# A change to a kernel

A Trainium2 kernel in raw Bass. Each change is traced through the code before it is run; then its result is given, and at the end why.

## The inputs

The reference program's inputs, by name, type and shape:

~~~text
x: float32 [3125, 256]
src: int32 [100000]
dst: int32 [100000]
edge_attr_32: float32 [100000, 32]
edge_type_3: int32 [100000]
L0_gnn_W_layer: float32 [256, 256]
L0_gnn_b_layer: float32 [256]
L0_gnn_w_a1: float32 [1, 256]
L0_gnn_b_a1: float32 [1]
L0_gnn_w_a2: float32 [1, 256]
L0_gnn_b_a2: float32 [1]
L0_ffn_attention_mask: float32 [8, 1, 1, 256]
L0_ffn_wr: float32 [256, 1]
L0_ffn_br: float32 [1]
L0_ffn_w1: float32 [256, 1024]
L0_ffn_b1: float32 [1024]
L0_ffn_w2: float32 [1024, 256]
L0_ffn_b2: float32 [256]
L1_gnn_weights: float32 [3, 3, 256, 256]
L1_gnn_roots: float32 [3, 256, 256]
L1_gnn_biases: float32 [3, 256]
L1_gnn_edge_w: float32 [32, 256]
L1_gnn_edge_b: float32 [256]
L1_ffn_Wr: float32 [256, 8]
L1_ffn_br: float32 [8]
L1_ffn_W1: float32 [8, 256, 512]
L1_ffn_b1: float32 [8, 512]
L1_ffn_W2: float32 [8, 512, 256]
L1_ffn_b2: float32 [8, 256]
L1_ffn_gamma: float32 [256]
L1_ffn_beta: float32 [256]
~~~

## The kernel

This version passes the check below. Parts that the changes do not touch are left out, as marked.

~~~python
import math
from contextlib import ExitStack
import concourse.bass as bass
from concourse import mybir
FP32 = mybir.dt.float32
BF16 = mybir.dt.bfloat16
FP16 = mybir.dt.float16
INT32 = mybir.dt.int32
UINT16 = mybir.dt.uint16
ALU = mybir.AluOpType
ACT = mybir.ActivationFunctionType
X_AXIS = mybir.AxisListType.X
ds = bass.ds
P = 128
N = 3125
D = 256
NT = -(-N // P)
# ... lines 18 to 20 left out
EP, EC = 125, 800
R = 3
F_ATTR = 32
LAYERS = 3
# ... lines 25 to 28 left out
BKT_A, BKT_B = NT, R * NT
def slots_tiles(buckets):
    return -(-((E + buckets * (P - 1)) // P) // 8) * 8
TA, TB = slots_tiles(BKT_A), slots_tiles(BKT_B)
QB = TB // 4
# ... lines 34 to 42 left out
assert TB // 4 % TURN == 6
# ... lines 44 to 47 left out
READY = [-(-((i + 1) * TB // NT) // 4) for i in range(NT)]
HC = D + 2
AC = D + 1
def build(nc, t, out):
    ctx = ExitStack()
    with ctx:
# ... lines 54 to 56 left out
        def S(name):
            if name not in sems:
                sems[name] = ctx.enter_context(nc.semaphore(name))
            return sems[name]
        def turns(h):
            return (TB // 4 - h + TURN - 1) // TURN
        def landed_before(l, h):
            return 64 * ((TA // 4 - h + 7) // 8) + l * 64 * ((TB // 4 - h + XG - 1) // XG)
# ... lines 65 to 93 left out
        x_sb = x_mem.rearrange("p (t d) -> p t d", d=D)
# ... lines 95 to 98 left out
        acc_mem = sb("acc_mem", [P, (BKT_B + 1) * AC])
        acc = acc_mem.rearrange("p (w c) -> p w c", c=AC)
# ... lines 101 to 106 left out
        winpB = sb("winpB", [1, TB // 4], INT32)
        ordp = sb("ordp", [1, 4 * NT], INT32)
        z_mem = sb("z_mem", [P, 5500])
        def z(lo, n, dt=FP32):
            assert lo + n <= 5500
            v = z_mem[:, lo:lo + n]
# ... lines 113 to 117 left out
        ident_b = sb("ident_b", [P, P], BF16)
        tri_b = sb("tri_b", [P, P], BF16)
# ... lines 120 to 122 left out
        vecs = sb("vecs", [P, 4, D])
# ... lines 124 to 131 left out
        base_r = acc_mem[:, o:o + EC]; o += EC
        base_p = [acc_mem[:, o + k * EC // 2:o + (k + 1) * EC // 2].bitcast(BF16) for k in range(3)]; o += 3 * EC // 2
        loA = acc_mem[:EP, o:o + EC // 2].bitcast(FP16); o += EC // 2
        iotaT = acc_mem[:, o:o + TB]; o += TB
        iota_h = acc_mem[:, o:o + TA // 2].bitcast(FP16); o += TA // 2
        winge = acc_mem[:, o:o + TB]; o += TB
        winbc = acc_mem[:, o:o + TB]; o += TB
        fill = acc_mem[:, o:o + 8 * RW]; o += 8 * RW
        pick = acc_mem[:EP, o:o + 80].bitcast(BF16); o += 80
        slotf = acc_mem[:EP, 0:EC]
        lone = acc_mem[:EP, 0:AHEAD * 256].bitcast(FP16).rearrange("p (h k s) -> p h k s", h=AHEAD, k=4)
        lput = acc_mem[:EP, AHEAD * 256:AHEAD * 768].bitcast(FP16).rearrange("p (h k v s) -> p h k v s", h=AHEAD, k=4, v=2)
        acc_end = (BKT_B + 1) * AC
        EREC = acc_end - 80 * RW - 2 * 640
        assert o <= EREC, o
        erec = acc_mem[:, EREC:EREC + 80 * RW].rearrange("p (h c w) -> p h c w", h=4, c=20)
        attr_in = acc_mem[:EP, EREC + 80 * RW:acc_end].rearrange("p (h c f) -> p h c f", h=2, f=F_ATTR)
        late_mem = [sort_mem[:, 7 * EC // 2 + k * 20 * RW:7 * EC // 2 + (k + 1) * 20 * RW] for k in range(4)]
        late_mem += [z(1650, 20 * RW), sb("late_rec", [P, 20 * RW])]
        late_recs = [m_.rearrange("p (c w) -> p c w", w=RW) for m_ in late_mem]
        held = xnt_mem[:, 0:BKT_A * EC // 2].bitcast(BF16).rearrange("p (b c) -> p b c", b=BKT_A)
        kringL = z(2460, 768, BF16).rearrange("p (k c) -> p k c", k=4)
        prodL = [z(3228 + k * 384, 384)[:EP] for k in range(2)]
        slotgL = z(3996, 20)[:EP]
        slot_i, row_i = (z(4016 + k * 20, 20, INT32)[:EP] for k in range(2))
        banks = ctx.enter_context(nc.psum_tensor("banks", [P, 8 * 512], FP32))[:]
# ... lines 158 to 163 stand in the diff
        recI = xn_mem[:, 0:TA].bitcast(INT32)
        recS = xn_mem[:, TA:TA + TA // 2].bitcast(BF16)
        padv = xn_mem[:, 2 * TA + TA // 2 + 4:3 * TA + TA // 2 + 4]
        assert AHEAD * 768 + 4 * TA <= 8 * EC
        tone = [m_.bitcast(FP16).rearrange("p (k t) -> p k t", k=4) for m_ in
                [xn_mem[:EP, h * 2 * TA:(h + 1) * 2 * TA] for h in range(2)] +
                [acc_mem[:EP, AHEAD * 768 + h * 2 * TA:AHEAD * 768 + (h + 1) * 2 * TA] for h in range(2)]]
        o = 4 * TA
        o += TA
        tx = xn_mem[:, o:o + TA]; o += TA
        winA = xn_mem[0:1, o:o + TA].bitcast(INT32); o += TA
        assert o <= NT * D
        htab = xt_mem[:, 0:NT * HC].rearrange("p (t c) -> p t c", c=HC)
        wl = z(32, 2 * D).rearrange("p (k d) -> p k d", k=2)
        xtr = z(544, 2 * D).rearrange("p (h c) -> p h c", h=2)
        dots = z(1056, 5 * D).rearrange("p (t d) -> p t d", d=D)
        tbl = z(32, 2 * TA).rearrange("p (t c) -> p t c", c=2)
        fm = z(4060, 160).rearrange("p (h n) -> p h n", h=2)
        o = 0
        seg1 = xt_mem[:, o:o + 3 * 512].bitcast(BF16).rearrange("p (h k s) -> p h k s", h=3, k=8); o += 3 * 512
        vsel = xt_mem[:, o:o + 1024].rearrange("p (k s) -> p k s", k=8); o += 1024
        segw = xt_mem[:, o:o + 1024].rearrange("p (k s) -> p k s", k=8); o += 1024
        onet = xt_mem[:, o:o + 2 * 1024].rearrange("p (h k s) -> p h k s", h=2, k=8); o += 2 * 1024
        assert o <= NT * HC
        winhot = z(4240, TA)
        a1t = z(5050, P)
        pay = acc_mem[:, (BKT_A + 1) * AC:(BKT_A + 1) * AC + 32 * HC].rearrange("p (h k c) -> p h k c", h=4, k=8)
        assert (BKT_A + 1) * AC + 32 * HC <= EREC
# ... lines 192 to 218 left out
        lw = xt_mem[:, 0:LAYERS * 8 * D].rearrange("p (l m d) -> p l m d", l=LAYERS, m=8)
# ... lines 220 to 223 left out
        oneh = z(1024, 1024).rearrange("p (h k s) -> p h k s", h=2, k=4)
        msg = z(2048, 8 * AC).rearrange("p (h k c) -> p h k c", h=2, k=4)
# ... lines 226 to 233 left out
        winB = sort_mem[0:1, 16 * D:16 * D + TB].bitcast(INT32)
# ... lines 235 to 238 left out
        turned = x_mem[:, 7 * D:11 * D]
# ... lines 240 to 244 left out
        biased = z(5000, D)
        gate = small[:, 0:64]
        wr_sb = small[:, 470:486].rearrange("p (k e) -> p k e", k=2)
        recB_d = dram("recB_d", [P * TB + 3 * EC, RW])
# ... lines 249 to 253 left out
        SORT_B = dict(nb=BKT_B, T=TB, key=keyB, n=0)
# ... lines 255 to 277 left out
        def _(sp):
            for dst, name in ((src_i, "src"), (dst_i, "dst"), (rel_i, "edge_type_3")):
                sp.dma_start(dst, t[name].rearrange("(p c) -> p c", c=EC)).then_inc(S("ids_loaded"), 16)
            def load_nodes():
                x_rows = t["x"][0:(NT - 1) * P, :].rearrange("(t p) d -> p t d", p=P)
                sp.wait_ge(S("x_zeroed"), 1)
                sp.dma_start(x_sb[:, 0:NT - 1, :], x_rows).then_inc(S("x_loaded"), 16)
                sp.dma_start(x_sb[0:LAST, NT - 1, :], t["x"][(NT - 1) * P:N, :]).then_inc(S("x_loaded"), 16)
                sp.dma_start(wl, t["W_layer_t"].rearrange("(k p) d -> p k d", p=P)).then_inc(S("att_w_loaded"), 16)
                for k, name in enumerate(("L0_gnn_b_layer", "L0_gnn_w_a1", "L0_gnn_w_a2")):
                    sp.dma_start(vecs[:, k, :], t[name].rearrange("(a d) -> a d", a=1).broadcast_to([P, D]))\
                        .then_inc(S("att_w_loaded"), 16)
                for k, name in enumerate(("L0_gnn_b_a1", "L0_gnn_b_a2")):
                    sp.dma_start(small[:, 320 + k:321 + k], t[name].rearrange("(a d) -> a d", a=1).broadcast_to([P, 1]))\
# ... lines 292 to 294 left out
            rows8 = recB_d[0:P * TB, :].rearrange("(p q t) c -> p q (t c)", p=P, t=8)
            for q in range(0, TB // 8, 27):
                n = min(27, TB // 8 - q)
                sp.dma_start(rows8[:, q:q + n, :], fill.rearrange("p (a c) -> p a c", a=1).broadcast_to([P, n, 8 * RW]))\
# ... lines 299 to 305 left out
            def load_rows(i):
                for h in range(2):
                    if i:
                        sp.wait_ge(S("rankedB"), 4 * i + 2 * h - 2)
                    rows = baseB_d[:, (2 * i + h) * 10 * BKT_B:(2 * i + h + 1) * 10 * BKT_B].rearrange("s (k c) -> s k c", k=2)
                    sp.dma_start(kringL[EP:, 2 * h:2 * h + 2, :5 * BKT_B], rows).then_inc(S(f"row{h}"), 16)
# ... lines 312 to 326 left out
            sp.dma_start(be_f, t["L1_gnn_edge_b"].rearrange("(a d) -> a d", a=1).broadcast_to([P, D]))\
# ... lines 328 to 332 left out
            for t0 in range(0, NT, 5):
                sp.wait_ge(S("x2_group"), t0 // 5 + 1)
                sp.dma_start(x2_d[t0 * P:(t0 + 5) * P, :].rearrange("(t p) d -> p t d", p=P), x_sb[:, t0:t0 + 5, :])\
# ... lines 336 to 338 left out
            recs = recB_d[0:P * TB, :].rearrange("(p t) w -> p (t w)", p=P)
# ... lines 340 to 363 left out
            def node_rows(rows, i):
                tt = sp.value_load(ordp[0:1, 4 * i:4 * i + 1], min_val=0, max_val=NT - 1)
                return rows.rearrange("(t p) d -> t p d", p=P)[ds(tt, 1), :, :].rearrange("t p d -> p (t d)")
# ... lines 367 to 391 left out
            for l in range(LAYERS):
                for r in range(R):
                    sp.dma_start(lw[:, l, 2 * r:2 * r + 2, :], t["L1_gnn_weights"][l, r].rearrange("(k p) d -> p k d", p=P))\
                        .then_inc(S("layer_w_loaded"), 16)
                sp.dma_start(lw[:, l, 6:8, :], t["L1_gnn_roots"][l].rearrange("(k p) d -> p k d", p=P))\
                    .then_inc(S("layer_w_loaded"), 16)
            sp.dma_start(vecs[:, 0:LAYERS, :], t["L1_gnn_biases"].rearrange("(a l) d -> a l d", a=1).broadcast_to([P, LAYERS, D]))\
# ... lines 399 to 423 left out
            for k, name in ((2, "L1_ffn_gamma"), (3, "L1_ffn_beta")):
                sp.dma_start(vecs[:, k, :], t[name].rearrange("(a d) -> a d", a=1).broadcast_to([P, D]))\
                    .then_inc(S("norm_w_loaded"), 16)
            sp.wait_ge(S("chosen"), 1)
            for c in range(2):
# ... lines 429 to 435 left out
                sp.dma_start(vecs[:, c, :], t["L1_ffn_b2"][ds(e, 1), :].broadcast_to([P, D])).then_inc(S("moe_w_loaded"), 16)
# ... lines 437 to 449 left out
        def _(pool):
            g = nc.gpsimd
            g.memset(x_sb[:, NT - 1, :], 0.0).then_inc(S("x_zeroed"), 1)
# ... lines 453 to 467 left out
            g.memset(tri_b, 1.0).then_inc(S("p_const"), 1)
            g.iota(iotaT, pattern=[[1, TB]], base=0, channel_multiplier=0,
                   allow_small_or_imprecise_dtypes=True).then_inc(S("p_const"), 1)
            g.memset(zeros, 0.0).then_inc(S("p_const"), 1)
            g.iota(addrB, pattern=[[1, EC]], base=P * TB - EP * EC, channel_multiplier=EC).then_inc(S("p_const"), 1)
# ... lines 473 to 476 left out
            pool.wait_ge(S("filled"), 16 * -(-(TB // 8) // 27))
# ... lines 478 to 501 left out
            for l in range(LAYERS):
# ... lines 503 to 523 left out
                looped(pool, TB // 4 // TURN, gather_x)
                gather_x(TB // 4 // TURN, TB // 4 % TURN)
        @block.scalar
        def _(act):
# ... lines 528 to 613 left out
            def turn_all(n, lo=0, hi=NT):
                for tt in range(lo, hi):
                    act.wait_ge(S("xn_all"), n * NT + tt + 1)
                    a.activation(xt[:, :, tt * P:(tt + 1) * P], bank[tt % 2][:, :D].rearrange("p (k n) -> p k n", k=2), ACT.Copy)\
                        .then_inc(S("xt_copied"), 1)
# ... lines 619 to 636 left out
            act.dma_start(vecs[:, 0, :], t["wr_mod"].rearrange("(a d) -> a d", a=1).broadcast_to([P, D]))\
                .then_inc(S("mod_v_loaded"), 16)
            act.dma_start(vecs[:, 1, :], t["L0_ffn_b2"].rearrange("(a d) -> a d", a=1).broadcast_to([P, D]))\
                .then_inc(S("mod_v_loaded"), 16)
            act.dma_start(br_sb, t["L0_ffn_br"].rearrange("(a d) -> a d", a=1).broadcast_to([P, 1]))\
                .then_inc(S("mod_v_loaded"), 16)
            sqrt_of_var(2)
            turn_all(0)
            act.wait_ge(S("mod_w_loaded"), 48)
            hidden(0, ACT.Gelu_apprx_tanh)
            def clear_windows(w, n):
                a.activation(acc_mem[:, w * AC:(w + n) * AC], zero.broadcast_to([P, n * AC]), ACT.Copy)\
                    .then_inc(S("acc_cleared"), 1)
            act.wait_ge(S("x2_ready"), 1)
            for i in range(NT):
                if R * i * AC <= EREC < R * (i + 1) * AC:
# ... lines 653 to 658 left out
            for l in range(LAYERS):
# ... lines 660 to 665 left out
                def relu(Q, h):
                    for j in range(2):
                        act.wait_ge(S("multiplied"), l * 2 * QB + 2 * Q + j + 1)
                        mm = msg[:, h % 2, 2 * j:2 * j + 2, :D]
                        a.activation(mm, mm, ACT.Relu).then_inc(S("msg_ready"), 1)
                def flatten(i):
                    n = l * NT + i
                    act.wait_ge(S("flushed_b"), l * TB + min(TB, 4 * READY[i]))
# ... lines 674 to 677 left out
                    for r in range(R):
                        last = a.activation(flat[:, r, :], acc[:, R * i + r, :D], ACT.Copy,
                                            scale=inv[:, R * i + r:R * i + r + 1])
                    last.then_inc(S("flat_ready"), 1)
                def keep_flat_turned(i, b):
                    n = l * NT + i
                    act.wait_ge(S("flat_turned"), 2 * n + b + 1)
                    if n:
                        act.wait_ge(S("applied"), n)
                    a.activation(turned[:, b * 512:(b + 1) * 512], bank[7], ACT.Copy).then_inc(S("turn_copied"), 1)
                if l == 0:
                    for q in range(5):
                        pack_attr(q, q, 0)
                for Q in range(QB + 6):
                    if Q < QB:
                        relu(Q, Q % TURN)
                    if l == 0 and Q + 5 < QB:
                        pack_attr(Q + 5, (Q + 5) % TURN, (Q + 5) // TURN)
                    for i in range(NT):
                        if Q == step_of(i, 1):
                            flatten(i)
                        if Q == step_of(i, 2) and l < LAYERS - 1:
                            act.wait_ge(S("flat_ready"), l * NT + i + 1)
                            clear_windows(R * i, R)
                        if Q == step_of(i, 3):
                            keep_flat_turned(i, 0)
                        if Q == step_of(i, 5):
                            keep_flat_turned(i, 1)
            sqrt_of_var(3)
            def gate_exponent(n):
# ... lines 708 to 718 stand in the diff
        def _(pe):
            m = nc.tensor
            pe.wait_ge(S("p_const"), FILL_MADE)
            def count_masks(s):
                nb, n_ = s["nb"], s["n"]
                before = n_ * BKT_B
                if n_:
                    pe.wait_ge(S("counts_read"), 1)
                for b in range(nb):
                    pe.wait_ge(S("onehot"), before + b + 1)
                    for half in range(2):
                        last = m.matmul(bank[half][:nb, :EC // 2], pick[:, 79 - b:79 - b + nb],
                                        mask_slot(b)[:, half * (EC // 2):(half + 1) * (EC // 2)], start=b == 0, stop=b == nb - 1)
                    last.then_inc(S("counted"), 1)
            def find_bases(s):
                nb, n_ = s["nb"], s["n"]
                pe.wait_ge(S("const_ready"), 1)
                pe.wait_ge(S("tiles_ready"), n_ + 1)
                earlier = tri[:nb, :nb]
                if n_ == 0:
                    earlier = before_
                    pe.wait_ge(S("order_step"), 1)
                    m.matmul(bank[5][:nb, 64:64 + nb], ones[:nb, :nb], weighed, start=True, stop=True)
                    m.matmul(bank[5][:nb, 160:161], weighed, ones[:nb, 0:1], start=True, stop=True).then_inc(S("order_pe"), 1)
                    pe.wait_ge(S("order_step"), 2)
                    m.matmul(bank[2][:nb, 2:3], earlier, ones[:nb, 0:1], start=True, stop=True)
                m.matmul(bank[2][:nb, 0:1], earlier, small[:nb, 1:2], start=True, stop=True).then_inc(S("tilesum"), 1)
                if n_ == 0:
                    pe.wait_ge(S("basecol_ready"), 1)
                    for k in range(8):
                        last = m.transpose(bank[3][:100, k * nb:(k + 1) * nb] if k * nb + nb <= 512 else
                                           bank[4][:100, (k * nb - 450):(k * nb - 450) + nb],
                                           cum[:nb, k * 100:(k + 1) * 100], ident[:nb, :nb])
                    last.then_inc(S("base_turned"), 1)
                pe.wait_ge(S("winge_ready"), n_ + 1)
                for lo in (0, 512):
                    n = min(512, s["T"] - lo)
                    last = m.matmul(bank[5 + lo // 512][:, :n], ones[:nb, :], winge[:nb, lo:lo + n], start=True, stop=True)
                last.then_inc(S("win_summed"), 1)
# ... lines 758 to 761 left out
            def rank_late(g):
# ... lines 763 to 768 left out
                m.matmul(late_bank(g), tri_b[:, :EP], hot_late(g), start=True, stop=True).then_inc(S("rankedB"), 1)
# ... lines 770 to 781 left out
            for n in range(2 * BKT_A):
                if n >= 4:
                    pe.wait_ge(S("rank_masked"), n - 3)
                m.matmul(rank_bank(n), tri_b[:, :EP], held[:, n // 2, half_row(n)], start=True, stop=True).then_inc(S("ranked"), 1)
# ... lines 786 to 790 left out
            def turn_xn(tt):
                if due(tt - 1):
                    pe.wait_ge(S("xn_turn_copied"), tt - 1)
                for k in range(2):
                    last = m.transpose(bank[4 + 3 * (tt % 2)][:, k * P:(k + 1) * P], xn[:, tt, k * P:(k + 1) * P], ident)
                last.then_inc(S("xn_turned"), 1)
            turn_xn(0)
            for tt in range(NT):
# ... lines 799 to 803 left out
                for k in range(2):
                    last = m.matmul(bank[2 + tt % 2][:, :D], xtr[:, tt % 2, k * P:(k + 1) * P], wl[:, k, :],
                                    start=(k == 0), stop=(k == 1))
                last.then_inc(S("h_made"), 1)
# ... lines 808 to 816 left out
            for b in range(2):
                n = min(512, TA - 512 * b)
                last = m.matmul(bank[6 + b][:, :n], a1t[:BKT_A, :], winhot[:BKT_A, 512 * b:512 * b + n], start=True, stop=True)
            last.then_inc(S("head_pe"), 1)
            def put_columns(Q, h):
                for k in range(4):
                    pe.wait_ge(S("tiles_hot"), 4 * Q + k + 1)
                    pe.wait_ge(S("values_put"), 8 * Q + 2 * k + 2)
                    for v in range(2):
                        for b in range(2):
                            n = min(512, TA - 512 * b)
                            last = m.matmul(bank[2 * v + b][:, :n], lput[:, h, k, v, :], tone[h][:, k, 512 * b:512 * b + n],
                                            start=Q == 0 and k == 0, stop=Q == EC // 4 - 1 and k == 3)
                    last.then_inc(S("column_put"), 1)
# ... lines 831 to 834 left out
            def turn_v(o, j):
# ... lines 836 to 838 left out
                for k in range(4):
                    last = m.transpose(bank[j][:, k * P:(k + 1) * P], vsel[:, 4 * j + k, :], ident)
                last.then_inc(S("v_turned"), 1)
            def turn_onehot(o):
# ... lines 843 to 845 left out
                for k in range(8):
                    last = m.transpose(turned_ps[:, k * P:(k + 1) * P], seg1[:, o % 3, k, :], ident_b)
                last.then_inc(S("oneh_turned"), 1)
            def look_up(o):
# ... lines 850 to 853 left out
                for k in range(8):
                    last = m.matmul(bank[3][:, 2 * k:2 * k + 2], onet[:, o % 2, k, :], tbl[:, 8 * o + k, :], start=True, stop=True)
                last.then_inc(S("am_ready"), 1)
            def sum_rows(o, k):
                tile = 8 * o + k
                if tile >= 3:
                    pe.wait_ge(S("flushed"), tile - 2)
                pe.wait_ge(S("weighted"), tile + 1)
                m.matmul(bank[4 + tile % 3][:, :AC], segw[:, k, :], pay[:, o % 4, k, :AC], start=True, stop=True)\
                    .then_inc(S("att_summed"), 1)
            pe.wait_ge(S("recI_ready"), 2)
            for s_ in range(OCTS + 3):
                turns_, sums_ = 0 <= s_ - 1 < OCTS, 0 <= s_ - 2 < OCTS
                if s_ >= 3:
                    sum_rows(s_ - 3, 7)
                if turns_:
                    turn_v(s_ - 1, 0)
                    turn_v(s_ - 1, 1)
                if sums_:
                    for k in range(3):
                        sum_rows(s_ - 2, k)
                if turns_:
                    look_up(s_ - 1)
                if sums_:
                    sum_rows(s_ - 2, 3)
                if s_ < OCTS:
                    turn_onehot(s_)
                if sums_:
                    for k in range(4, 7):
                        sum_rows(s_ - 2, k)
# ... lines 884 to 891 stand in the diff
                    for k in range(2):
                        last = m.transpose(bank[tt % 2][:, k * P:(k + 1) * P], rows[:, tt, k * P:(k + 1) * P], ident)
                    last.then_inc(S("xn_all"), 1)
            def count_reached(step):
                if step > 9:
                    return
                pe.wait_ge(S("router_ready"), step + 1)
                if step < 8:
                    m.matmul(bank[7][:, 0:15], ones, reached, start=True, stop=True).then_inc(S("router_pe"), 1)
                elif step == 8:
                    m.matmul(bank[7][:, 0:NT], tri, equal, start=True, stop=True)
                    m.matmul(bank[7][:, 32:32 + NT], ones, equal, start=True, stop=True)
                    m.matmul(bank[7][:, 64:65], ones, digit, start=True, stop=True).then_inc(S("router_pe"), 1)
            def two_products(n, choose=None):
                def up(c, m_):
                    for j in range(8):
                        if choose and isinstance(c, int) and 0 < 8 * c + j <= 10:
                            choose(8 * c + j - 1)
                        if due(c * 8 + j - 3):
                            pe.wait_ge(S("hid_ready"), n * 56 + c * 8 + j - 3)
                        for k in range(2):
                            last = m.matmul(bank[j % 4][:, :m_], w1_sb[:, k, j * P:(j + 1) * P], xt[:, k, ds(c * 512, m_)],
                                            start=(k == 0), stop=(k == 1))
                        last.then_inc(S("up_done"), 1)
                def down(c, h, m_):
                    pe.wait_ge(S("hid_ready"), n * 56 + c * 8 + 8)
                    for q in range(m_ // P):
                        if due(c * 4 + q - 3):
                            pe.wait_ge(S("tok_added"), n * NT + c * 4 + q - 3)
                        for j in range(8):
                            last = m.matmul(bank[4 + q][:, :D], hid_sb[:, h, j, q * P:(q + 1) * P], w2_sb[:, j, :],
                                            start=(j == 0), stop=(j == 7))
                        last.then_inc(S("tok_done"), 1)
# ... lines 925 to 927 left out
                if n:
                    pe.wait_ge(S("moe_w_scaled"), 1)
                down(0, 0, 512)
                with pe.Fori(1, 3) as i:
                    up(2 * i, 512)
                    down(2 * i - 1, 1, 512)
                    up(2 * i + 1, 512)
                    down(2 * i, 0, 512)
                up(6, NP_ - 6 * 512)
                down(5, 1, 512)
                down(6, 0, NP_ - 6 * 512)
            turn_all(0, "xn2_ready", xn)
            pe.wait_ge(S("mod_w_loaded"), 48)
            two_products(0, choose=count_reached)
            for l in range(LAYERS):
                if l == 0:
                    pe.wait_ge(S("edge_w_ready"), 1)
                    pe.wait_ge(S("tok_added"), NT)
                def turn(Q, place):
                    pe.wait_ge(S("attr_packed"), Q + 1)
                    m.transpose(place, attc[:, Q % 2, :], ident).then_inc(S("rec_turned"), 1)
                def project(Q):
                    h = Q % TURN
                    if l == 0:
                        pe.wait_ge(S("attr_ready"), Q + 1)
                    else:
# ... lines 954 to 959 stand in the diff
                    for k in range(4):
                        rows = slice(32 * k, 32 * k + 32)
                        last = m.matmul(proj[:, k, :D], at[rows, h, :], we[rows, :], start=False, stop=True)
                    last.then_inc(S("projected"), 1)
                def sums(Q):
                    pe.wait_ge(S("seg_ready"), l * QB + Q + 1)
                    for k in range(4):
# ... lines 967 to 981 stand in the diff
                        pe.wait_ge(S("flat_ready"), n + 1)
                        if n:
                            pe.wait_ge(S("turn_copied"), 2 * n)
                            pe.wait_ge(S("biased"), n)
                    else:
                        pe.wait_ge(S("turn_copied"), 2 * n + 1)
                        pe.wait_ge(S(f"xw_loaded{i % 2}"), 16 * used_before(l, i) + 16)
                    for r in (2 * b, 2 * b + 1):
                        rows = flat[:, r, :] if r < R else xw[:, i % 2, :]
# ... lines 991 to 1004 stand in the diff
                        project(Q + 1)
                    if Q < QB:
# ... lines 1007 to 1020 stand in the diff
                last = m.matmul(bank[5][:, k:k + 1], ycol[0:1, 0, k * P:(k + 1) * P], ones[0:1, 0:1], start=True, stop=True)
            last.then_inc(S("rows_summed"), 1)
            pe.wait_ge(S("gate_w_loaded"), 32)
            pe.wait_ge(S("mean_ready"), 2)
# ... lines 1025 to 1031 stand in the diff
            two_products(1)
        @block.vector
        def _(dve):
            v = nc.vector
            st = Steps(dve, "dve_step")
            dve.wait_ge(S("p_const"), GRID_MADE - 2)
            st.did(v.tensor_copy(numbers, iota))
            st.did(v.tensor_scalar(ident, iota, iota_col, None, ALU.is_equal))
            st.did(v.tensor_scalar(ident_b, iota, iota_col, None, ALU.is_equal))
            st.did(v.tensor_scalar(tri, iota, iota_col, None, ALU.is_gt))
            v.tensor_scalar(tri_b[:EP, :], iota[:EP, :], iota_col[:EP], None, ALU.is_gt).then_inc(S("const_ready"), 1)
            dve.wait_ge(S("ids_loaded"), 48)
            st.did(v.tensor_single_scalar(hi_i, dst_i, 7, ALU.logical_shift_right))
            st.did(v.tensor_single_scalar(lo_i, dst_i, 127, ALU.bitwise_and))
            st.settle()
            st.run(v.scalar_tensor_tensor(keyB, hi_i, float(R), rel_i, ALU.mult, ALU.add))
            def make_items():
                st.did(v.tensor_copy(itemB[:, 0, :].bitcast(INT32), src_i))
                st.run(v.tensor_copy(itemB[:, 1, :], lo_i))
                dve.sem_inc(S("items_ready"), 1)
            def split_ids():
                dve.wait_ge(S("p_const"), ALL_MADE)
                st.did(v.tensor_single_scalar(hi_i, src_i, 7, ALU.logical_shift_right))
                st.did(v.tensor_single_scalar(lo_i, src_i, 127, ALU.bitwise_and))
                st.did(v.tensor_scalar(dstm, dst_i, float(-MID), None, ALU.add))
                st.settle()
                st.did(v.tensor_copy(keyA, hi_i))
# ... lines 1059 to 1071 left out
            def find_bases(s):
                nb, n_, T = s["nb"], s["n"], s["T"]
                before = n_ * BKT_B
                half = EC // 2
# ... lines 1076 to 1086 left out
                for b in range(2):
                    st.did(v.tensor_copy(cnt[:nb, b * half:(b + 1) * half], bank[b][:nb, :half]))
# ... lines 1089 to 1162 left out
            def late_onehot(g):
# ... lines 1164 to 1166 left out
                io = numbers[:EP, 0:BKT_B].rearrange("p (a b) -> p a b", a=1).broadcast_to([EP, 5, BKT_B])
                ky = keyB[:, g * 5:g * 5 + 5].rearrange("p (c a) -> p c a", a=1).broadcast_to([EP, 5, BKT_B])
# ... lines 1169 to 1180 left out
            def late_address(i):
# ... lines 1182 to 1185 left out
                v.scalar_tensor_tensor(addrB[:EP, i * 20:(i + 1) * 20], row_i, float(TB), slot_i, ALU.mult, ALU.add)\
# ... lines 1187 to 1204 left out
            def layer_norm(n, dst, done, src=x_sb, stats_made=False, group=NT):
# ... lines 1206 to 1222 left out
            def inverse_std(lo, hi):
                var, inverse = sd[:, lo:hi], rs[:, lo:hi]
                half = root[:, :hi - lo]
                st.settle()
                st.run(v.tensor_scalar(var, mv[:, lo:hi, 1], EPS, None, ALU.add))
                st.run(v.tensor_single_scalar(half.bitcast(INT32), var.bitcast(INT32), 1, ALU.logical_shift_right))
                st.run(v.tensor_scalar(inverse.bitcast(INT32), half.bitcast(INT32), -1.0, float(0x5f3759df), ALU.mult, ALU.add))
                for _ in range(4):
                    st.run(v.scalar_tensor_tensor(half, inverse, -0.5, inverse, ALU.mult, ALU.mult))
                    st.run(v.tensor_tensor(half, half, var, ALU.mult))
                    st.run(v.scalar_tensor_tensor(inverse, half, 1.5, inverse, ALU.add, ALU.mult))
            def normalize(dst, src, lo, hi):
                inverse_std(lo, hi)
                for tt in range(lo, hi):
# ... lines 1237 to 1263 left out
            def take_dots(tt):
                dve.wait_ge(S("h_read"), tt + 1)
                for c, dst in ((1, a1), (2, a2)):
                    st.did(v.scalar_tensor_tensor(dots[:, 2 * (tt % 2) + c - 1, :], htab[:, tt, :D], 1.0, vecs[:, c, :],
                                                  ALU.mult, ALU.mult, accum_out=dst[:, tt:tt + 1]))
            copy_turned_xn(0)
            for tt in range(NT):
# ... lines 1271 to 1277 left out
                v.tensor_tensor(htab[:, tt, :D], bank[2 + tt % 2][:, :D], vecs[:, 0, :], ALU.add).then_inc(S("h_read"), 1)
# ... lines 1279 to 1297 left out
            st.did(v.tensor_scalar(winA, winbc[0:1, :TA], float(AC), None, ALU.mult))
# ... lines 1299 to 1301 left out
            def hot_columns(Q, h):
                if Q >= AHEAD:
                    dve.wait_ge(S("column_put"), 4 * (Q - AHEAD) + 4)
                v.tensor_tensor(lone[:, h, :, :], numbers[:EP].rearrange("p (a s) -> p a s", a=1).broadcast_to([EP, 4, P]),
                                loA[:, 4 * Q:4 * Q + 4].rearrange("p (c a) -> p c a", a=1).broadcast_to([EP, 4, P]),
# ... lines 1307 to 1335 left out
            st.did(v.memset(acc_mem[:, :(BKT_A + 1) * AC], 0.0))
            st.settle()
            def one_hots(o):
                if o >= 3:
                    dve.wait_ge(S("weighted"), 8 * (o - 2))
                v.tensor_tensor(seg1[:, o % 3, :, :], numbers.rearrange("p (a s) -> p a s", a=1).broadcast_to([P, 8, P]),
                                recS[:, 8 * o:8 * o + 8].rearrange("p (c a) -> p c a", a=1).broadcast_to([P, 8, P]),
# ... lines 1343 to 1377 left out
            def offsets_A(q):
                return nc.values_load_multi_w_load_instructions(
                    winA[0:1, 4 * q:4 * q + 4], [mybir.EngineType.DVE], min_val=0, max_val=BKT_A * AC,
                    skip_runtime_bounds_check_because="the windows are clamped to the spare one as they are made")[1]
            def flush_A(o, k, wins):
# ... lines 1383 to 1386 left out
                a_ = acc_mem[:, ds(wins[k % 4], AC)]
                v.scalar_tensor_tensor(a_, a_, fm[:, o % 2, 72 + k:73 + k], bank[4 + tile % 3][:, :AC], ALU.mult, ALU.add)\
                    .then_inc(S("flushed"), 1)
            for s_ in range(OCTS + 3):
                turns_, sums_ = 0 <= s_ - 1 < OCTS, 0 <= s_ - 2 < OCTS
                late = [g for g in range(4 * RANKED_BESIDE, 4 * BODIES) if s_ in (late_step(g), late_step(g) + 1)]
                if s_ >= 3:
                    wins = offsets_A(2 * (s_ - 3) + 1)
                    flush_A(s_ - 3, 4, wins)
                    flush_A(s_ - 3, 5, wins)
                if turns_:
                    maxima(s_ - 1, 0)
                if s_ >= 3:
                    flush_A(s_ - 3, 6, wins)
                if turns_:
                    maxima(s_ - 1, 1)
                if s_ >= 3:
                    flush_A(s_ - 3, 7, wins)
                if turns_:
                    running_max(s_ - 1)
                if sums_:
                    wins = offsets_A(2 * (s_ - 2))
                    flush_A(s_ - 2, 0, wins)
                if turns_:
                    rescale(s_ - 1)
                if sums_:
                    flush_A(s_ - 2, 1, wins)
# ... lines 1414 to 1420 left out
                if sums_:
                    flush_A(s_ - 2, 2, wins)
# ... lines 1423 to 1430 left out
                if sums_:
                    flush_A(s_ - 2, 3, wins)
            def offsets(Q):
                return nc.values_load_multi_w_load_instructions(
                    winB[0:1, 4 * Q:4 * Q + 4], [mybir.EngineType.DVE], min_val=0, max_val=BKT_B * AC,
                    skip_runtime_bounds_check_because="the windows are clamped to the spare one as they are packed")[1]
            def flush(Q, k, wins, bank_, summed, flushed, off):
                if due(Q * 4 + k):
                    dve.wait_ge(flushed, off + Q * 4 + k)
                if k % 2 == 0:
                    dve.wait_ge(summed, off + Q * 4 + k + 2)
                a_ = acc_mem[:, ds(wins[k], AC)]
                v.tensor_tensor(a_, a_, bank_[:, :AC], ALU.add).then_inc(flushed, 1)
# ... lines 1444 to 1447 left out
            for tt in range(NT):
                st.did(v.scalar_tensor_tensor(x_sb[:, tt, :], acc[:, tt, :D], rs[:, tt:tt + 1], x_sb[:, tt, :],
# ... lines 1450 to 1452 left out
            def token_tile(n, tt):
                dve.wait_ge(S("tok_done"), n * NT + tt + 1)
                y = ycol[:, tt % 2, :]
                v.tensor_tensor(y, bank[4 + tt % 4][:, :D], vecs[:, 1, :], ALU.add).then_inc(S("tok_added"), 1)
# ... lines 1457 to 1460 left out
            for t0 in range(0, NT, 5):
                st.run(v.tensor_tensor(tok_dots, xn[:, t0:t0 + 5, :], vecs[:, 0:1, :].broadcast_to([P, 5, D]), ALU.mult))
# ... lines 1463 to 1481 left out
            def largest_reached(key, first):
                st.run(v.memset(prefix, 0.0))
                for n, unit in enumerate((4096.0, 256.0, 16.0, 1.0)):
                    st.run(v.tensor_scalar(bounds, iota[:, 1:16], unit, prefix, ALU.mult, ALU.add))
                    st.run(v.tensor_tensor(at_least, key.rearrange("p (a t) -> p a t", a=1).broadcast_to([P, 15, NT]),
                                           bounds.rearrange("p (d a) -> p d a", a=1).broadcast_to([P, 15, NT]), ALU.is_ge))
# ... lines 1488 to 1523 left out
            st.run(v.tensor_copy(small[:, 1:2], row))
            for c in range(3):
                st.run(v.tensor_scalar(small[:, 2 + c:3 + c], small[:, 1:2], float(c), None, ALU.is_equal))
            st.run(v.tensor_scalar(wb, wb, small[:, 2:3], None, ALU.mult))
            for c in range(2):
                st.run(v.scalar_tensor_tensor(wb, be_p[c], small[:, 3 + c:4 + c], wb, ALU.mult, ALU.add))
            st.run(v.memset(zero, 0.0))
            dve.sem_inc(S("edge_w_ready"), 1)
            for tt in range(NT):
                cf = coef[:, tt:tt + 1]
                y = token_tile(0, tt)
                st.run(v.scalar_tensor_tensor(y, y, cf, xn[:, tt, :], ALU.mult, ALU.add))
                st.run(v.tensor_tensor(x_sb[:, tt, :], x_sb[:, tt, :], y, ALU.add))
                if tt % 5 == 4:
                    dve.sem_inc(S("x2_group"), 1)
                norm_stats(x_sb, tt)
                if tt % 5 == 4:
                    normalize(xn, x_sb, tt - 4, tt + 1)
                    dve.sem_inc(S("state_ready"), 1)
            dve.sem_inc(S("x2_ready"), 1)
            for u in range(4):
                dve.wait_ge(S(f"edges_put{u}"), BODIES // 4 * 320)
            st.did(v.memset(msg[:, :, :, D:AC], 1.0))
            st.did(v.tensor_copy(column_numbers, iota))
            for k in range(4):
                st.run(v.tensor_scalar(winB4[:, :, k], winpB, 7 * k, 127, ALU.logical_shift_right, ALU.bitwise_and))
# ... lines 1550 to 1556 stand in the diff
                    if Q >= TURN:
                        dve.wait_ge(S("projected"), Q - TURN + 1)
                        dve.wait_ge(S(f"at_moved{h}"), Q // TURN * 16)
                    v.tensor_copy(at[:, h, :], turned_attr).then_inc(S("attr_ready"), 1)
                def compare(Q):
                    h = Q % TURN
                    dve.wait_ge(S(f"fed{h}"), fed_before(l, h) + Q // TURN * 16 + 16)
                    v.tensor_tensor(oneh[:, Q % 2, :, :], column_numbers.rearrange("p (a s) -> p a s", a=1).broadcast_to([P, 4, P]),
                                    rec[h][:, :, W_SEG:W_SEG + 1].broadcast_to([P, 4, P]), ALU.is_equal)\
                        .then_inc(S("seg_ready"), 1)
                def multiply(Q, j):
                    h = Q % XG
                    if j == 0:
                        dve.wait_ge(S(f"landed{h}"), landed_before(l, h) + Q // XG * 64 + 64)
                        if Q > 1:
                            dve.wait_ge(S("summed"), l * TB + 4 * Q - 4)
                        dve.wait_ge(S("projected"), l * QB + Q + 1)
                    v.tensor_tensor(msg[:, Q % 2, 2 * j:2 * j + 2, :D], proj[:, 2 * j:2 * j + 2, :D],
                                    xg[h][:, 2 * j:2 * j + 2, :], ALU.mult).then_inc(S("multiplied"), 1)
                def keep_counts(i):
                    dve.wait_ge(S("flushed_b"), l * TB + min(TB, 4 * READY[i]))
                    three = inv[:, R * i:R * i + R]
                    st.run(v.tensor_scalar(three, acc[:, R * i:R * i + R, D], 1.0, None, ALU.max))
                    st.run(v.reciprocal(three, three))
                    dve.sem_inc(S("inv_ready"), 1)
                def update(i):
                    n, h = l * NT + i, i % 2
# ... lines 1584 to 1590 stand in the diff
                        if n >= 2:
                            dve.wait_ge(S(f"window_stored{h}"), 16 * used_before(l, i))
                        v.scalar_tensor_tensor(xs[:, h, :], biased, 0.0, xw[:, h, :], ALU.max, ALU.add).then_inc(S("updated"), 1)
                        return
                    st.run(v.scalar_tensor_tensor(biased, biased, 0.0, xw[:, h, :], ALU.max, ALU.add))
                    dve.wait_ge(S(f"x2w_loaded{h}"), 16 * (i // 2) + 16)
                    st.run(v.tensor_tensor(biased, biased, x2w[:, h, :], ALU.add))
                    at_x, at_mv = (nc.values_load_multi_w_load_instructions(
                        ordp[0:1, 4 * i + k:4 * i + k + 1], [mybir.EngineType.DVE], min_val=0, max_val=(NT - 1) * wide,
                        skip_runtime_bounds_check_because="the order of the windows is a permutation of them")[1][0]
                        for k, wide in ((1, D), (2, 2)))
                    v.tensor_copy(xn_mem[:, ds(at_x, D)], biased).then_inc(S("updated"), 1)
                    st.run(v.bn_stats(stats[:, i, :], biased))
                    st.run(v.bn_aggr(pair, stats[:, i, :]))
                    st.run(v.tensor_copy(mv_mem[:, ds(at_mv, 2)], pair))
                if l == 0:
                    for q in range(4):
                        dve.wait_ge(S("rec_turned"), 4)
                        v.tensor_copy(at[:, q, :], bank[5][:, q * P:(q + 1) * P]).then_inc(S("attr_ready"), 1)
                for Q in range(QB + 9):
                    if Q < QB:
                        multiply(Q, 0)
                        multiply(Q, 1)
                    if Q == 1:
                        dve.wait_ge(S("acc_cleared"), NT + 1 + l * NT)
                    if 0 < Q <= QB:
                        wins = offsets(Q - 1)
                        flush_B(Q - 1, 0, wins)
                        flush_B(Q - 1, 1, wins)
                    if Q < QB:
                        compare(Q)
                    if 0 < Q <= QB:
                        flush_B(Q - 1, 2, wins)
                        if l == 0 and Q + 3 < QB:
                            copy_attr(Q + 3)
                        flush_B(Q - 1, 3, wins)
# ... lines 1627 to 1636 left out
            layer_norm(3, x_sb, "xn4_ready", src=xn, stats_made=True, group=5)
# ... lines 1638 to 1687 left out
            st.run(v.tensor_scalar(vecs[:, 0, :], vecs[:, 0, :], small[:, 494:495], None, ALU.mult))
            st.run(v.scalar_tensor_tensor(vecs[:, 1, :], vecs[:, 1, :], small[:, 495:496], vecs[:, 0, :], ALU.mult, ALU.add))
            dve.sem_inc(S("moe_w_scaled"), 1)
            dve.wait_ge(S("norm_w_loaded"), 32)
            for tt in range(NT):
                st.run(v.tensor_tensor(xn[:, tt, :], xn[:, tt, :], vecs[:, 3, :], ALU.add))
                y = token_tile(1, tt)
                st.run(v.tensor_tensor(x_sb[:, tt, :], x_sb[:, tt, :], y, ALU.add))
                norm_stats(x_sb, tt)
                if tt % 5 == 4 and tt < NT - 1 or tt >= NT - 2:
                    lo = tt // 5 * 5 if tt < NT - 1 else tt
                    normalize(x_sb, x_sb, lo, tt + 1)
                    xx, oo = x_sb[:, lo:tt + 1, :], xn[:, lo:tt + 1, :]
                    st.run(v.tensor_tensor(xx, xx, vecs[:, 2:3, :].broadcast_to([P, tt + 1 - lo, D]), ALU.mult))
# ... lines 1702 to 1728 left out
~~~

## The check

Each version is built for the chip and then run in the instruction-level simulator with its race detector on. The run must end, and the outputs must be finite and agree with the reference within bounds. A version can fail by a data race, a semaphore race, a deadlock, NaN or inf, wrong values, a read of memory that it has not written, or a refusal by the build. The simulator fills memory that was never written with NaN and refuses most reads of bytes that still belong to an earlier tile.

## Change 1, to the kernel above

~~~diff
--- before.py
+++ after.py
@@ -158,6 +158,10 @@
         bank = [banks[:, 512 * k:512 * (k + 1)] for k in range(8)]
         turned_ps = bank[2].bitcast(BF16)
         column_numbers = bank[4][:, 0:P]
+        def sum_bank(tile):
+            return bank[5 + tile % 2] if tile < TB - 2 else bank[1 + tile % 2]
+        def product_bank(i):
+            return bank[7] if i < NT - 1 else bank[3]
         turned_attr = bank[6][:, 3 * P:4 * P]
         numbers = bank[7][:, 3 * P:4 * P]
         proj = banks[:, 0:2048].rearrange("p (k n) -> p k n", k=4)
@@ -708,11 +712,12 @@
                 act.wait_ge(S("gate_exp"), n + 1)
                 gx = gate[0:1, (8, 24, 40)[n]:(16, 32, 41)[n]]
                 a.activation(gx, gx, ACT.Exp).then_inc(S("gate_exp_done"), 1)
+            turn_all(1, 0, 8)
             gate_exponent(0)
             gate_exponent(1)
-            turn_all(1, 0, 10)
+            turn_all(1, 8, 17)
             gate_exponent(2)
-            turn_all(1, 10, NT)
+            turn_all(1, 17, NT)
             act.wait_ge(S("moe_w_loaded"), 128)
             hidden(1, ACT.Gelu)
         @block.tensor
@@ -884,8 +889,8 @@
                 for g in range(4 * RANKED_BESIDE, 4 * BODIES):
                     if s_ == late_step(g):
                         rank_late(g)
-            def turn_all(n, ready, rows):
-                for tt in range(NT):
+            def turn_all(n, ready, rows, lo=0, hi=NT):
+                for tt in range(lo, hi):
                     pe.wait_ge(S(ready), tt // 5 + 1)
                     if due(tt - 1):
                         pe.wait_ge(S("xt_copied"), n * NT + tt - 1)
@@ -954,6 +959,8 @@
                         pe.wait_ge(S(f"at_moved{h}"), kept_before(l, h) + Q // TURN * 16 + 16)
                     if l or Q:
                         pe.wait_ge(S("multiplied"), l * 2 * QB + 2 * Q)
+                    if l and Q == 0:
+                        pe.wait_ge(S("biased"), l * NT)
                     for k in range(4):
                         rows = slice(32 * k, 32 * k + 32)
                         m.matmul(proj[:, k, :D], one16[rows, :], wb[rows, :], start=True, stop=False)
@@ -967,15 +974,19 @@
                         tile = 4 * Q + k
                         if k % 2 == 0:
                             pe.wait_ge(S("msg_ready"), l * 2 * QB + 2 * Q + k // 2 + 1)
-                        if l or tile >= 2:
+                        if (l or tile >= 2) and tile < TB - 2:
                             pe.wait_ge(S("flushed_b"), l * TB + max(0, tile - 1))
                         if l == 0 and k == 3 and Q + 4 < QB:
                             turn(Q + 4, turned_attr)
-                        m.matmul(bank[5 + tile % 2][:, :AC], oneh[:, Q % 2, k, :], msg[:, Q % 2, k, :], start=True, stop=True)\
+                        m.matmul(sum_bank(tile)[:, :AC], oneh[:, Q % 2, k, :], msg[:, Q % 2, k, :], start=True, stop=True)\
                             .then_inc(S("summed"), 1)
                 if l == 0:
                     for q in range(4):
                         turn(q, bank[5][:, q * P:(q + 1) * P])
+                def stay_busy(n):
+                    for _ in range(n):
+                        m.matmul(bank[0].rearrange("p (a c) -> p a c", a=4), ident_b,
+                                 tri_b.rearrange("p (a c) -> p a c", a=1).broadcast_to([P, 4, P]), start=True, stop=True)
                 def turn_window(i, b):
                     n = l * NT + i
                     if b == 0:
@@ -991,14 +1002,16 @@
                         for c in range(2):
                             last = m.transpose(bank[7][:, (2 * (r % 2) + c) * P:(2 * (r % 2) + c + 1) * P], rows[:, c * P:(c + 1) * P], ident)
                     last.then_inc(S("flat_turned"), 1)
-                def apply(i):
+                def apply(i, half):
                     n = l * NT + i
-                    pe.wait_ge(S("turn_copied"), 2 * n + 2)
+                    pe.wait_ge(S("turn_copied"), 2 * n + half + 1)
                     if n == 0:
                         pe.wait_ge(S("layer_w_loaded"), 16 * 13)
-                    for r in range(8):
-                        last = m.matmul(bank[7][:, :D], turned[:, r * P:(r + 1) * P], lw[:, l, r, :], start=(r == 0), stop=(r == 7))
-                    last.then_inc(S("applied"), 1)
+                    for r in range(4 * half, 4 * half + 4):
+                        last = m.matmul(product_bank(i)[:, :D], turned[:, r * P:(r + 1) * P], lw[:, l, r, :],
+                                        start=(r == 0), stop=(r == 7))
+                    if half:
+                        last.then_inc(S("applied"), 1)
                 project(0)
                 for Q in range(QB + 7):
                     if Q + 1 < QB:
@@ -1007,14 +1020,25 @@
                         sums(Q)
                     for i in range(NT):
                         if Q == step_of(i, 2):
+                            if i == NT - 1:
+                                stay_busy(12)
                             turn_window(i, 0)
+                            if i == NT - 1:
+                                stay_busy(3)
                         if Q == step_of(i, 4):
                             turn_window(i, 1)
+                            if i == NT - 1:
+                                apply(i, 0)
                         if Q == step_of(i, 6):
-                            apply(i)
+                            if i < NT - 1:
+                                apply(i, 0)
+                            apply(i, 1)
+            stay_busy(24)
             for tt in range(NT):
                 pe.wait_ge(S("xn4_ready"), tt // 5 + 1)
                 last = m.matmul(bank[4][0:1, :D], ones[:, 0:1], x_sb[:, tt, :], start=(tt == 0), stop=(tt == NT - 1))
+                if tt % 5 == 4 and tt < NT - 1:
+                    turn_all(1, "xn4_ready", x_sb, 2 * (tt // 5), 2 * (tt // 5) + 2)
             last.then_inc(S("rows_summed"), 1)
             pe.wait_ge(S("mean_ready"), 1)
             for k in range(2):
@@ -1025,7 +1049,7 @@
             for k in range(2):
                 last = m.matmul(bank[6][0:1, 0:NE], small[:, 490 + k:491 + k], wr_sb[:, k, :], start=(k == 0), stop=(k == 1))
             last.then_inc(S("logits_made"), 1)
-            turn_all(1, "xn4_ready", x_sb)
+            turn_all(1, "xn4_ready", x_sb, 8)
             pe.wait_ge(S("top_ready"), 1)
             m.matmul(bank[5][:, 0:2], ones[0:1, :], gate[0:1, 56:58], start=True, stop=True).then_inc(S("top_spread"), 1)
             pe.wait_ge(S("moe_w_loaded"), 128)
@@ -1550,7 +1574,7 @@
             st.run(v.tensor_scalar(winB, winB, float(AC), None, ALU.mult))
             for l in range(LAYERS):
                 def flush_B(Q, k, wins):
-                    flush(Q, k, wins, bank[5 + k % 2], S("summed"), S("flushed_b"), l * TB)
+                    flush(Q, k, wins, sum_bank(4 * Q + k), S("summed"), S("flushed_b"), l * TB)
                 def copy_attr(Q):
                     h = Q % TURN
                     dve.wait_ge(S("rec_turned"), Q + 1)
@@ -1584,7 +1608,7 @@
                     dve.wait_ge(S("applied"), n + 1)
                     if n:
                         dve.wait_ge(S("updated"), n)
-                    v.tensor_tensor(biased, bank[7][:, :D], vecs[:, l, :], ALU.add).then_inc(S("biased"), 1)
+                    v.tensor_tensor(biased, product_bank(i)[:, :D], vecs[:, l, :], ALU.add).then_inc(S("biased"), 1)
                     dve.wait_ge(S("biased"), n + 1)
                     dve.wait_ge(S(f"xw_loaded{h}"), 16 * used_before(l, i) + 16)
                     if l < LAYERS - 1:
~~~

### Trace

1. The hunks in order.
 - (a) New helpers: `sum_bank(tile)` gives bank 5/6, or bank 1/2 for the last two tiles of a layer. `product_bank(i)` gives bank 7, or bank 3 for the last window.
 - (b) Scalar: `turn_all(1, ...)` is split 0-8, 8-17, 17-NT around the three `gate_exponent` calls.
 - (c) Tensor `turn_all` gains `lo, hi`.
 - (d) `project`: new wait on `biased >= l*NT` for `l and Q == 0`.
 - (e) `sums`: the `flushed_b` wait is dropped for the last two tiles; the output goes to `sum_bank`.
 - (f) `stay_busy(n)` writes bank 0 from `ident_b`, `tri_b`.
 - (g) `apply` is split in halves; half 0 waits `turn_copied >= 2n+1`.
 - (h) Schedule: filler at the last window, early `apply(NT-1, 0)`, `stay_busy(24)`, and `turn_all(1)` interleaved with the row sums in bank 4.
 - (i) The later `turn_all` starts at 8.
 - (j) Vector: `flush_B` and `update` read the new banks.

2. Constants. N=3125, P=128, so NT=25; the row-sum loop has 25 trips. `tt % 5 == 4 and tt < 24` holds at 4, 9, 14, 19, giving `turn_all` ranges 0-2, 2-4, 4-6, 6-8. The later call does 8-25. Each tile is turned once and in order. TB is a multiple of 8, so TB-2 is even: tile TB-2 goes to bank 1 and TB-1 to bank 2, k=2 and k=3 of Q=QB-1.

3. Do banks 1 and 2 collide with `proj`? `proj` is banks 0-3. `project(QB-1)` was issued at Q=QB-2, and `project(Q+1)` is not issued at Q=QB-1. The reader of `proj` for QB-1 is `multiply(QB-1, j)`; j=0 reads banks 0,1 and j=1 reads banks 2,3. `sums` at k=2 waits `msg_ready >= l*2*QB + 2Q + 2`, which follows `relu` j=1, which waited `multiplied >= l*2*QB+2Q+2`. Both multiplies have finished before the k=2 sum writes bank 1. Tile TB-1 in bank 2 follows the same wait. Closed.

4. The dropped `flushed_b` wait protected reuse of bank 5/6, which these tiles no longer write. Does it guard anything else? At the next layer tile 0 waits `flushed_b >= l*TB + max(0,-1)` = l*TB, so all earlier flushes are done. Tile 1 gives the same. Tile 2 of the new layer waits l*TB+1. Closed. The flush side: `flush(Q,k,...)` waits `summed` at k=0 for off+4Q+2 and at k=2 for off+4Q+4, the latter covering both new banks. `flush_B` passes `sum_bank(4*Q+k)`, evaluated with Q-1=QB-1, so 4Q+2=TB-2 and bank 1. They agree.

5. Next layer `project(0)` writes banks 0-3. Flushes of tiles TB-2, TB-1 read banks 1, 2. The wait in `project` for l≥1, Q=0: `multiplied >= l*2*QB`, and new `biased >= l*NT`. Biased of the last window comes after `applied` of the last window, after `flat_ready`, after `flatten(24)` which waits `flushed_b >= l*TB + min(TB, 4*READY[24])`. READY[24]=ceil(TB/4)=QB, so the min is TB. The flushes were done. It also covers bank 3's reader, `biased` itself. `stay_busy` bank 0 writes are PE writes, in queue order. Closed.

6. Bank 0 for `stay_busy(12)` at Q=step_of(24,2). `step_of` is left out, but window 24 depends on READY[24]=QB; with loops to QB+7 and `step_of(i,6)` needing to fit, step_of(24,2) lies at about QB+2. Last reader of bank 0 is `multiply(QB-1, 0)`, shown finished by the `msg_ready` wait in `sums(QB-1)`, earlier on the same PE queue. This holds if step_of(24,2) ≥ QB-1; loop end QB+6 and six phases force step_of(24,6) ≤ QB+6. The vector loop's `flush_B` of QB-1 at Q=QB reads banks 5, 6, 1 and 2, not 0. No other engine touches bank 0 here. Shape: output [P, 4, 128] =512 fp32, one bank; moving `tri_b` broadcast [P,4,P], a zero step on a read. `ident_b` is bf16 [128,128] and `tri_b` bf16.

7. Are `tri_b` and `ident_b` fully written and stable? `g.memset(tri_b, 1.0)` writes all 128 partitions, then `tri_b[:EP, :]` is overwritten by the vector. PE waits on `const_ready` in `find_bases`, before. Values are 0/1, finite. No later writer of them is printed; other lines are left out.

8. `stay_busy(24)` after layer 2, before the row-sum loop: bank 0. At layer 2 the last reader is again the multiply. Next, `turn_all(1)` writes bank[tt%2], banks 0 and 1. Bank 1 held tile TB-2, flushed before `flat_ready` of window 24, and PE waited on that in `turn_window`. The filler precedes the transposes on the same queue. Bank 3 is read by `biased` of window 24 and not written until `two_products(1)`, later than `xn4_ready`. Closed.

9. Bank 3 for `apply(24, 0)`. At step_of(24,4) it writes bank 3; `proj` readers finished long before. Half 0 reads `turned[:, 0:512]`, waits `turn_copied >= 2n+1`, which is `keep_flat_turned(i,0)` done. The `start` is r==0, `stop` r==7; the group is open in bank 3 while `turn_window` has already written bank 7. Between halves PE issues nothing else into bank 3 for i=24, because no `project` is left. For i<24 both halves run consecutively in bank 7, half 0 waiting 2n+1 and half 1 waiting 2n+2, as before. But half 0 in bank 7 starts after only `turn_copied >= 2n+1`: `turn_window(i,1)` wrote bank 7 and `keep_flat_turned(i,1)` on Scalar reads all of bank 7 to make `turn_copied` 2n+2. `apply(i,0)` for i<24 issues r=0 with start=True into `bank[7][:, :D]` while that Scalar copy may not yet have read it.

10. Is there another wait that orders it? In `apply(i, 0)` the lines are `pe.wait_ge(S("turn_copied"), 2 * n + half + 1)`, i.e. 2n+1, and for n=0 `layer_w_loaded`. Already `turn_window(i,1)` waited `turn_copied >= 2n+1`, so the new wait adds nothing. Between `turn_window(i,1)` at step_of(i,4) and `apply(i,0)` at step_of(i,6) PE runs two Q steps, if steps are consecutive. Their `sums(Q)` waits on `msg_ready`, an increment by Scalar in `relu(Q)`.
 - Scalar's order: at each Q, `relu` first, then `keep_flat_turned(i,1)` at step_of(i,5).
 - For mid windows, PE at Q=step_of(i,6)=s+2 (s=step_of(i,4)) runs `sums(s+2)` before the window loop, if steps are consecutive. `sums(s+2)` waits `msg_ready >= ...2(s+2)+2`, from Scalar's `relu(s+2)`. If step_of(i,5)=s+1, Scalar issued `keep_flat_turned(i,1)` at Q=s+1, before `relu(s+2)`.
 - Scalar is strict FIFO, by the Trainium skill's TensorE page. Does the wait transfer completion? `relu(s+2)`'s increment comes after the earlier ACTIVATE in the same queue, so that ACTIVATE has read its input.

11. The correction: for mid windows the order thus runs through `msg_ready`, provided that window's apply step is ≤ QB-1. For windows near the tail with step_of(i,6) ≥ QB, no `sums` runs at that Q. Window 23: READY[23]=ceil(ceil(24*TB/25)/4), roughly 0.96*QB, so if its step starts at READY, it lies QB/25 steps before the end. EP*EC=100000 edges; TB ≥ 100000/128 + 75*127/128 ≈ 781+74=855 → ceil to 856; QB=214. READY[23]=ceil(822/4)=206. Phase 6 then falls around 212, up to QB-1=213 at an offset of one. `step_of` is left out; window 24 has READY 214 and loop end 220, so step_of(24,6) ≤ QB+6=220, making step_of(i,k) at most READY+k for i=24. With the same rule window 23 applies at 206+6=212 < 214. `sums(212)` precedes it on PE, and Scalar's `keep_flat_turned(23,1)` at 211 precedes `relu(212)`.

12. Does same-engine FIFO order satisfy the race detector for Scalar's read of bank 7? `flat_ready` incremented by `last` alone over three activations already relies on in-order completion on Scalar, in the passing code. The `turn_copied` count itself also says nothing to PE here, but `msg_ready` comes later in Scalar order. Window 24 uses bank 3 and half 0 early, so bank 7 is still being read by Scalar while bank 3 is written: the helper was made for that. Half 1 waits 2n+2. It closes.

13. `turned[:, 0:512]` overwrite: `keep_flat_turned(i+1,0)` waits `applied >= n`, incremented after half 1 only. Bank 7 reuse by the next `turn_window` waits `biased >= n` when b==0; window 24's product in bank 3 is covered too. After `stay_busy(12)`, `turn_window(24,0)` keeps its waits.

14. Transposes of `x_sb` interleaved with the bank 4 sum. `start=(tt==0)` and `stop=(tt==24)` in bank 4; the transposes write banks 0/1, so no bits of bank 4 are cleared. `turn_all(1,...,0,2)` waits `xn4_ready >= 1` (tile 0), `due(-1)`-style guard, `xt_copied >= NT + tt - 1` for tt ≥ 2 or as `due` says. Scalar `turn_all(1,0,8)` now comes before `gate_exponent(0)`, so copies 0-7 need only `xn_all`; PE's tiles 0-7 are done without gates. Then PE goes to logits. Tiles 8,9: tile 8 needs `xt_copied` 25+7, met by the first part. Tile 10 needs 25+9, i.e. copy of tile 8, after Scalar's `gate_exponent(1)`, which waits `gate_exp` from the vector after `logits_made`, which PE issues before tile 8. Copies 17+ come after it too, and `gate_exponent(2)` must follow only vector work whose source does not need PE past tile 18; PE's wait for `top_ready` and its `top_spread` come after PE's `turn_all`, needing 25 tiles.

15. Cycle check on `gate_exponent(2)`: it is `gate[40:41]`, the top-two exponent. It precedes `top_ready`, and PE waits `top_ready` after all turns. Previously Scalar had it before copy 10, so it depended on PE no later than tile 11; now the split is at 17, later. No cycle. Does `xt`'s write at tile 0 in Scalar clash with earlier readers? `xt` is a view whose memory is left out; the copy now runs before `logits_made`. `lw` is in `xt_mem`: `lw = xt_mem[:, 0:LAYERS*8*D]` = 6144 floats, read by `apply`. `xt` writes wait `xn_all`, which follows the last `apply` in the PE queue. PE writes complete in order, so the reads are finished. Closed.

16. Forecast: nothing printed breaks. The riskiest new access is `apply(i, 0)` writing bank 7 after only `turn_copied >= 2n+1`; it is closed by the `msg_ready` wait of `sums` at that step, on an unseen `step_of` bounded by the loop end. The residual risk is a data race there if a late window's steps fall past QB.

Verdict before the run: it passes the check (chance of passing: 66 in 100).

### Result

The version failed with a data race.

~~~text
PsumBankConflict: PSUM bank conflict (core 0): PE WRITE(banks) and the earlier Activation READ(banks) both use PSUM bank 7, partitions 0-31, and nothing orders them: the earlier instruction is Activation instruction #4436 and engine PE is only synchronized with Activation instructions through #4434.
Prior Instruction I-20475 : ACT Activation wait:S[applied]>=23 out=[dt.float32@x_mem_set+2304:[[6400, 128], [1, 512]]] in=[dt.float32@banks_set+3584:[[4096, 128], [1, 512]], 0, 1, 0] func=ActivationFunctionType.Copy  update:S[turn_copied]++1
Current Instruction I-40696 :  PE Matmult wait:S[turn_copied]>=47 out=[dt.float32@banks_set+3584:[[4096, 128], [1, 256]]] in=[dt.float32@xnt_mem_set+6400:[[12850, 128], [1, 256]], dt.float32@x_mem_set+1792:[[6400, 128], [1, 128]]] start_tensor_calc=True stop_tensor_calc=False tile_size=(128, 128) tile_position=(0, 0) 
~~~

## Trying a fix

The write is PE's `apply(23, 0)` in layer 0: half 0 waits for 2*23 + 0 + 1 = 47. The earlier read is Activation's `keep_flat_turned(23, 1)`: it waits for `applied` 23, and 2304 = 7*256 + 512 is the second half of `turned`. It raises `turn_copied` only to 48. `pe.wait_ge(S("turn_copied"), 2 * n + half + 1)` set this off; before it, the wait was `2 * n + 2`. Steps 10 to 12 borrow an order from `msg_ready`, but PE is synchronized only through #4434, short of #4436. A product in bank 7 must wait for both copies in either half. Only the last window's half 0, which writes bank 3, may start after one. Mending the wait in `apply` serves every window and layer.

~~~diff
--- before.py
+++ after.py
@@ -1005,5 +1005,5 @@
                 def apply(i, half):
                     n = l * NT + i
-                    pe.wait_ge(S("turn_copied"), 2 * n + half + 1)
+                    pe.wait_ge(S("turn_copied"), 2 * n + (half + 1 if i == NT - 1 else 2))
                     if n == 0:
                         pe.wait_ge(S("layer_w_loaded"), 16 * 13)
~~~

For windows 0 to 23, both halves now wait for 2n + 2, so Scalar's second read of bank 7 is complete before the product's first write. That was the count before the change, so no new cycle of waits arises. Window 24 keeps its early half in bank 3. The remaining risk is a second fault hidden by this one, in the tail banks 0 to 3 or in the turns between the row sums. Chance of passing: 86 in 100.

The patched version passed the check.

The run confirms that waiting for both copies orders bank 7. It shows no second fault, though the patched version was not run on a chip. The patch cures the fault and adds no more order than the kernel had before. It gives up only half 0's earlier start for windows 0 to 23; the early half of window 24 stays.

## Why change 1 failed

The rule is that a matmul into a PSUM bank and quadrant must be ordered after the last read of that bank and quadrant by another engine. `product_bank(i)` moves only window 24, so windows 0 to 23 still owe bank 7 that order. `turn_window(i, 1)` had already waited for the first copy, so half 0's own wait added nothing.

Before the change, the wait `2 * n + 2` protected these lines directly.

A chip is exposed too (not run): the Trainium skill's PSUM page gives an error and wrong reads when a TensorE write meets a ScalarE read in one bank and quadrant. Even without such an overlap, an early write would replace columns not yet copied.

The trace in hindsight. Step 9 found the exact pair, but its "as before" holds at most for half 1: before the change, all eight matmuls waited for `2 * n + 2`. Step 10's chain through `msg_ready` is only conditional, and step 11 closed the case wrongly. Its 206 and 214 recount correctly (the code floors 24*TB/25 to 821, where step 11 has 822; the result is the same). But 206+6 assumes a `step_of` that the loop's end bounds only for the last window: `range(QB + 7)` caps window 24 at 220 and by itself caps window 23 no lower.

The message contradicts the chain: had PE waited in `sums` for a `relu` that follows the copy, it would have been synchronized past that copy.

The printed lines sufficed for suspicion. No wait in `apply(i, 0)` covers the second copy, and the wait was lowered for all windows while `product_bank` moved one. Step 16 named this very access as the riskiest, yet forecast a pass. Step 12's claim that the case closes rests on the same assumption.

To carry over. When a split lowers a semaphore wait because one iteration got its own PSUM bank, check every iteration that keeps the old bank for a wait on that bank's last reader. An order borrowed from another stream's wait must be checked at the tail, where that stream ends.
